# A change to a kernel

A Trainium2 kernel in raw Bass. Each change is traced through the code before it is run; then its result is given, and at the end why.

## The inputs

From the reference program:

~~~python
kernel_name = 'mk_sandwich_d1_jaxref_r4_2397e0'
~~~

The reference program's inputs, by name, type and shape:

~~~text
L0_attn_h_t: float32 [4, 2048, 512]
L0_attn_Wc: float32 [512, 128]
L0_attn_bc: float32 [128]
L0_attn_Wcq: float32 [128, 512]
L0_attn_bcq: float32 [512]
L0_attn_Wqr: float32 [128, 256]
L0_attn_bqr: float32 [256]
L0_attn_Wckv: float32 [512, 128]
L0_attn_bckv: float32 [128]
L0_attn_Wck: float32 [128, 512]
L0_attn_bck: float32 [512]
L0_attn_Wkr: float32 [512, 256]
L0_attn_bkr: float32 [256]
L0_attn_Wv: float32 [128, 512]
L0_attn_bv: float32 [512]
L0_attn_Wo: float32 [512, 512]
L0_attn_bo: float32 [512]
L0_ffn_gate_w: float32 [64, 512]
L0_ffn_gate_up_proj: float32 [64, 512, 384]
L0_ffn_down_proj: float32 [64, 192, 512]
L0_ffn_shared_gate_w: float32 [384, 512]
L0_ffn_shared_up_w: float32 [384, 512]
L0_ffn_shared_down_w: float32 [512, 384]
~~~

## The kernel

This version passes the check below. Parts that the changes do not touch are left out, as marked.

~~~python
from contextlib import ExitStack
import numpy as np
import concourse.bass as bass
from concourse import mybir
F32 = mybir.dt.float32
F32R = mybir.dt.float32r
BF16 = mybir.dt.bfloat16
I32 = mybir.dt.int32
U32 = mybir.dt.uint32
ALU = mybir.AluOpType
ACT = mybir.ActivationFunctionType
AX = mybir.AxisListType
P = 128
T = 4 * 2048
NT = T // P
D = 512
KD = D // P
H = 16
DH = 32
DR = 16
DQ = DH + DR
HS = 64
DC = 128
SCALE = 1.0 / float(np.sqrt(DQ))
E = 64
TOPK = 6
CAP = 128
I = 192
SI = 384
EPS = 1e-5
B4 = 4
NBLK = P // (2 * B4)
BIG = 1.0e30
PI = I // 2
NW = 4
G = 2
GU = SI + E // 2
C_ID, C_TRI, C_NEG, C_IOTA, C_ROW, C_TILE, C_MISS, C_END = np.cumsum([0, P, P, B4, P, 1, 1, 1]).tolist()
def constants():
    c = np.zeros((P, C_END), np.float32)
    p = np.arange(P)
    c[:, C_ID:C_ID + P] = np.eye(P)
    c[:, C_TRI:C_TRI + P] = p[:, None] <= p[None, :]
    c[:, C_NEG:C_NEG + B4] = np.where((p[:, None] // H) % B4 == np.arange(B4), 0.0, -BIG)
    c[:, C_IOTA:C_IOTA + P] = p[None, :]
    c[:, C_ROW] = p
    c[:, C_TILE] = P * p
    c[:, C_MISS] = P - T - p
    return c
class Count:
    def __init__(self, sem, per, total, n=1, place=0):
        self.sem, self.per, self.total, self.n, self.place = sem, per, total, n, place
    def at(self, t, k=None):
        k = self.per if k is None else k
        if not isinstance(t, int):
            return t * (self.per // self.n) + (k - self.place * self.per // self.n)
        m = (t - self.place) // self.n
        return min(max(m * self.per + k, 0) if m >= 0 else 0, self.total // self.n * self.per)
def settle(eng):
    eng.nop(nofuse=True)
def layer_kernel(nc, x, cst, w_lat, b_lat, w_q, b_q, w_ck, b_ck, w_v, b_v, w_o, b_o,
                 w_gu, w_sd, w_eg, w_ed, out):
    x1_d = nc.dram_tensor("x1_scratch", (T, D), F32).ap()
    xf_d = nc.dram_tensor("xf_scratch", (T + CAP, D + E), F32).ap()
    acc_d = [nc.dram_tensor(f"acc_scratch{n}", (T + CAP, D), F32).ap() for n in range(2)]
    h_d = nc.dram_tensor("h_scratch", (T, SI), F32).ap()
    v_d = nc.dram_tensor("v_scratch", (2, P, D), F32).ap()
    o_d = nc.dram_tensor("o_scratch", (2, P, D), F32).ap()
    rank_d = nc.dram_tensor("rank_scratch", (NT, E, P), BF16).ap()
    with ExitStack() as ctx:
        def sb(name, shape, dt=F32):
            return ctx.enter_context(nc.sbuf_tensor(name, shape, dt))
        with ExitStack() as early:
            wlat, wq, wck, wv = (early.enter_context(nc.sbuf_tensor(name, shape, F32R)) for name, shape in (
# ... lines 75 to 77 left out
        w_in = [Count(ctx.enter_context(nc.semaphore(f"w_in{n}")), 32, E, NW, n) for n in range(NW)]
        w1_d = w_eg.rearrange("e (p c) n -> (e p) (c n)", c=KD)
        w2_d = w_ed.rearrange("e (p c) n -> (e p) (c n)", c=2)
        def load_expert(sp, e, place):
            a, b = ((w1_d[e * P:(e + 1) * P, :], w2_d[e * PI:(e + 1) * PI, :]) if isinstance(e, int) else
                    (w1_d[bass.ts(e, P), :], w2_d[bass.ts(e, PI), :]))
            sp.dma_start(w1[:, place].rearrange("p c n -> p (c n)"), a).then_inc(w_in[place].sem, 16)
            sp.dma_start(w2[0:PI, place].rearrange("p c n -> p (c n)"), b).then_inc(w_in[place].sem, 16)
# ... lines 86 to 88 left out
        ranks_in = ctx.enter_context(nc.semaphore("ranks_in"))
# ... lines 90 to 92 left out
def group(ap):
    return ap.rearrange("(g p r) d -> (g p) (r d)", p=P, r=G)
def token_pipeline(nc, x, cst, w_lat, b_lat, w_q, b_q, w_ck, b_ck, w_v, b_v, w_o, b_o, w_gu,
                   x1_d, xf_d, h_d, acc_d, v_d, o_d, rank_d, wlat, wq, wck, wv, load_expert, c, tri, all_ranks, ranks_in):
    ctx = ExitStack()
    with ctx:
        def sb(name, shape, dt=F32):
            return ctx.enter_context(nc.sbuf_tensor(name, shape, dt))
        def sem(name):
            return ctx.enter_context(nc.semaphore(name))
        def count(name, per=1, n=1, place=0):
            return Count(sem(name), per, NT, n, place)
        bank = [ctx.enter_context(nc.psum_tensor(f"bank{n}", [P, 512], F32)) for n in range(2, 8)]
        score_ps = ctx.enter_context(nc.psum_tensor("score_ps", [P, 1024], F32))
        b2, b3, b4, b5, b6, b7 = (b[:] for b in bank)
        s0, s1 = score_ps[:, 0:512], score_ps[:, 512:1024]
        rank_ps = s1[0:E, 0:P]
        ident = c[:, C_ID:C_ID + P]
        mhalf = sb("mhalf", [P, 1])
        wo = sb("wo", [P, 2, KD, D], F32R)
        wgu = sb("wgu", [P, 2, KD, 2 * GU], F32R)
        blat = sb("blat", [P, 512])
        bq = sb("bq", [P, H * DQ])
        bck = sb("bck", [P, D])
        bv = sb("bv", [P, D])
        bo = sb("bo", [P, D])
        xin = sb("xin", [P, 2, D])
        xn = sb("xn", [P, D])
        xT = sb("xT", [P, 2, KD, P], F32R)
        lat = sb("lat", [P, 2 * DC])
        latT = sb("latT", [P, 2, 2, 2, P], F32R)
        q = sb("q", [P, H, HS])
        k = sb("k", [P, 2, H, HS])
        v = sb("v", [P, D])
        vbd = sb("vbd", [P, 2, NBLK, 2, DH])
        qT_all = sb("qT", [P, P, H])
        kT_all = sb("kT", [P, P, H])
        qT, kT = qT_all[0:DQ], kT_all[0:DQ]
        prob = sb("prob", [P, NBLK, B4, H])
        probT = sb("probT", [P, 8, P])
        o = sb("o", [P, D])
        oin = sb("oin", [P, D])
        oT = sb("oT", [P, 2, KD, P], F32R)
        y = sb("y", [P, D])
# ... lines 137 to 153 left out
        srec = sb("srec", [P, NBLK])
        lg = sb("lg", [P, E + 2])
        top = sb("top", [P, 8])
        rep = sb("rep", [P, 8])
        lgr = sb("lgr", [P, E + 2])
        ntop = sb("ntop", [P, 1])
        ex = sb("ex", [P, E])
        esum = sb("esum", [P, 1])
        erec = sb("erec", [P, 1])
        chosen = sb("chosen", [P, E], BF16)
        rank = sb("rank", [E, 2, P], BF16)
        qs, ks = qT_all[:].rearrange("p t h -> p (t h)"), kT_all[:].rearrange("p t h -> p (t h)")
        vs = vbd[:].rearrange("p a n b d -> p (a n b d)")
        ps, pts = prob[:].rearrange("p n t h -> p (n t h)"), probT[:].rearrange("p n t -> p (n t)")
        parts = [(qs[:, 512 * n:512 * n + 512], wlat, n, w_lat[n * P:(n + 1) * P, :]) for n in range(KD)]
        parts += [(ks[:, 0:H * DQ], wq, 0, w_q), (ks[:, 768:1280], wck, 0, w_ck), (ks[:, 1280:1792], wv, 0, w_v)]
        parts += [(vs[:, D * n:D * n + D], wo, n, w_o[n * P:(n + 1) * P, :]) for n in range(KD)]
        parts += [(stage, wgu, n, w_gu[n * P:(n + 1) * P, :])
                  for n, stage in enumerate((ps[:, 0:2 * GU], pts[:, 0:2 * GU], qs[:, 0:2 * GU], qs[:, 1024:1024 + 2 * GU]))]
        SPLIT_BEFORE = {13: 4, 14: 4}
        PART_AT = [-1] * 4 + [0] * 9 + [1] * 2
        consts_in = sem("consts_in")
# ... lines 176 to 179 left out
        part_lo = sem("part_lo")
        scratch_init = sem("scratch_init")
        zeroed = sem("zeroed")
# ... lines 183 to 186 left out
        v_in = [count(f"v_in{n}", 32, 2, n) for n in range(2)]
# ... lines 188 to 215 left out
        a_pT = count("a_pT", 2)
# ... lines 217 to 223 left out
        d_latT = count("d_latT")
        d_oT = count("d_oT")
        d_xfT = count("d_xfT")
        d_y = count("d_y")
        d_lat = count("d_lat", 2)
        d_q = count("d_q", 2)
        d_k = count("d_k")
        d_v = count("d_v")
        d_s = count("d_s", 9)
        d_pv = count("d_pv")
        d_h = count("d_h", 4)
        d_r = count("d_r", 9)
        g_rstd = [count(f"g_rstd{n}", 2) for n in range(3)]
        g_x1 = count("g_x1")
        block = ctx.enter_context(nc.Block())
        FIRST, LOOP, LAST = -2, 8, NT + 6
        REST = NT - 2
        PAIRS = (REST - LOOP) // 2
        assert LOOP + 2 * PAIRS == REST
        def active(t):
            return not isinstance(t, int) or 0 <= t < NT
        def pipeline(eng, iteration):
            for i in range(FIRST, LOOP):
                iteration(i, i % 2)
            with eng.Fori(0, PAIRS) as r:
                for u in range(2):
                    iteration(r * 2 + (LOOP + u), (LOOP + u) % 2)
            for i in range(REST, LAST):
                iteration(i, i % 2)
        def rows(ap, t):
            return ap[t * P:(t + 1) * P, :] if isinstance(t, int) else ap[bass.ts(t, P), :]
        @block.sync
        def _(sp):
# ... lines 257 to 259 left out
            for n, (stage, _, _, src) in enumerate(parts):
                if n in SPLIT_BEFORE:
                    sp.wait_ge(part_lo, SPLIT_BEFORE[n])
                sp.dma_start(stage, src).then_inc(part_in[n], 16)
                if n == KD - 1:
                    sp.dma_start(blat[:], b_lat.partition_broadcast(P)).then_inc(latent_bias_in, 16)
            def load_ranks(a, b):
                sp.dma_start(all_ranks[a:b].rearrange("n e t -> n (e t)"),
                             rank_d[a:b].rearrange("n e t -> n (e t)")).then_inc(ranks_in, 16)
            def iteration(i, par):
                if active(i - 3):
                    sp.wait_ge(d_pv.sem, d_pv.at(i - 3))
                    sp.wait_ge(o_in.sem, o_in.at(i - 5))
                    dst = o_d[1 - par].rearrange("(c g b t) (h d) -> g b (t h) c d", c=8, g=2, b=2, h=H)
                    src = o[:].rearrange("p (c b d) -> p b c d", c=8, b=2)
                    for g in range(2):
                        for b in range(2):
                            sp.dma_start(dst[g, b], src[64 * g:64 * g + 64, b]).then_inc(o_out.sem, 16)
                    sp.wait_ge(o_out.sem, o_out.at(i - 3))
                    sp.wait_ge(pe_oT.sem, pe_oT.at(i - 4))
# ... lines 280 to 284 left out
                if isinstance(i, int) and i == FIRST:
                    sp.wait_ge(zeroed, 2)
                    sp.dma_start(xf_d[T:T + CAP, :], zero[:]).then_inc(scratch_init, 16)
                    for a in acc_d:
# ... lines 289 to 297 left out
                if active(i - 5):
                    for a in acc_d:
                        sp.dma_start(rows(a, i - 5), zero[:, 0:D]).then_inc(acc_out.sem, 16)
                if active(i - 6):
                    sp.wait_ge(a_rank.sem, a_rank.at(i - 6))
                    settle(sp)
                    dst = rank_d[i - 6] if isinstance(i, int) else rank_d[bass.ds(i - 6, 1)].rearrange("o e t -> (o e) t")
                    sp.dma_start(dst, rank[:, par, :]).then_inc(rank_out[par].sem, 16)
                if isinstance(i, int) and i == 1:
                    sp.wait_ge(zeroed, 3)
                if active(i - 1):
                    sp.wait_ge(d_v.sem, d_v.at(i - 1))
                    sp.wait_ge(v_in[1 - par].sem, v_in[1 - par].at(i - 3))
                    sp.dma_start(v_d[1 - par], v[:]).then_inc(v_out.sem, 16)
                    sp.wait_ge(v_out.sem, v_out.at(i - 1))
                    settle(sp)
                    sp.wait_ge(pe_pv.sem, pe_pv.at(i - 3))
                    settle(sp)
                    src = v_d[1 - par].rearrange("(cg b t) (j d) -> b (t j) cg d", cg=NBLK, b=2, j=H)
                    for b in range(2):
                        sp.dma_start(vbd[64 * b:64 * b + 64, 1 - par, :, b, :], src[b]).then_inc(v_in[1 - par].sem, 16)
                if active(i - 5):
                    sp.wait_ge(d_r.sem, d_r.at(i - 5))
                    settle(sp)
                    sp.dma_start(rows(xf_d, i - 5), xf[:, 1 - par, :]).then_inc(xf_out[1 - par].sem, 16)
                    sp.wait_ge(d_h.sem, d_h.at(i - 5))
                    settle(sp)
                    sp.dma_start(rows(h_d, i - 5), h[:]).then_inc(h_out.sem, 16)
                if isinstance(i, int) and i == NT + 2:
                    for n in range(2):
# ... lines 328 to 343 left out
        def _(pe):
            pe.wait_ge(consts_in, 16)
            pe.wait_ge(cast_done, 1)
            def transposes(dst, srcs, done):
                for n, s in enumerate(srcs):
                    last = nc.tensor.transpose(dst[0:s.shape[1], n * P:(n + 1) * P], s, ident)
                last.then_inc(done.sem, 1)
            def product(dst, lhs, rhs, low, t, done):
                for n, (a, b) in enumerate(zip(lhs, rhs)):
                    nc.tensor.matmul(dst, a[:, 0], b[:, 0], start=(n == 0), stop=False)
                    nc.tensor.matmul(dst, a[:, 0], b[:, 1], start=False, stop=False)
                pe.wait_ge(low.sem, low.at(t))
                for n, (a, b) in enumerate(zip(lhs, rhs)):
                    last = nc.tensor.matmul(dst, a[:, 1], b[:, 0], start=False, stop=(n == len(lhs) - 1))
                last.then_inc(done.sem, 1)
            def turn(src, done, n, dst):
                transposes(dst, [src[:, 2 * m:2 * m + 2, :].rearrange("p h d -> p (h d)")
                                 for m in range(4 * n, 4 * n + 4)], done)
            def scores(blocks):
                for blk in blocks:
                    for g in range(2):
                        t0 = (blk // 2) * 16 + g * 8 + (blk % 2) * B4
                        last = nc.tensor.matmul(score_ps[64 * g:64 * g + 64, blk * 64:blk * 64 + 64],
                                                qT[:, t0:t0 + B4, :].rearrange("p t h -> p (t h)"),
                                                kT[:, t0:t0 + B4, :].rearrange("p t h -> p (t h)"),
                                                start=True, stop=True)
                return last
            def iteration(i, par):
# ... lines 372 to 378 left out
                if isinstance(i, int) and i == 0:
                    pe.wait_ge(part_lo, KD)
                if isinstance(i, int) and i == 1:
                    pe.wait_ge(part_lo, KD + 3)
                if isinstance(i, int) and i == 2:
                    pe.wait_ge(part_lo, len(parts))
                if active(i):
                    pe.wait_ge(a_xT.sem, a_xT.at(i))
                    pe.wait_ge(d_q.sem, d_q.at(i - 2))
                    product(b5, [xT[:, :, n, :] for n in range(KD)], [wlat[:, :, n, :] for n in range(KD)], d_xT, i, pe_lat)
                if active(i - 5):
                    pe.wait_ge(d_ln[2].sem, d_ln[2].at(i - 5))
                    pe.wait_ge(a_pT.sem, a_pT.at(i - 3, 1))
                    transposes(s0, [xf[:, 1 - par, n * P:(n + 1) * P] for n in range(KD)], pe_xfT)
                if active(i - 2):
                    pe.wait_ge(d_k.sem, d_k.at(i - 2))
                    pe.wait_ge(d_lat.sem, d_lat.at(i - 2))
                    pe.wait_ge(a_qT.sem, a_qT.at(i - 2, 2))
                    turn(k[:, par], pe_kT, 0, b3)
                    pe.wait_ge(d_xT.sem, d_xT.at(i))
                    turn(k[:, par], pe_kT, 1, b2)
                if active(i - 1):
# ... lines 401 to 408 left out
                            d_xfT, i - 5, pe_gu)
                if active(i - 5):
                    pe.wait_ge(d_pv.sem, d_pv.at(i - 3))
                    product(b4[:, 0:GU], [xfT[:, :, n, :] for n in range(KD)], [wgu[:, :, n, GU:] for n in range(KD)],
                            d_xfT, i - 5, pe_gu)
                if active(i - 2):
                    pe.wait_ge(a_kT.sem, a_kT.at(i - 2))
                    pe.wait_ge(d_xfT.sem, d_xfT.at(i - 5))
                    pe.wait_ge(a_pT.sem, a_pT.at(i - 3))
                    settle(pe)
                    scores(range(0, NBLK // 2)).then_inc(pe_s.sem, 1)
                if active(i - 3):
                    pe.wait_ge(o_in.sem, o_in.at(i - 3))
                    pe.wait_ge(a_kT.sem, a_kT.at(i - 2, 2))
                    transposes(b3, [oin[:, n * P:(n + 1) * P] for n in range(KD)], pe_oT)
                if active(i - 2):
                    pe.wait_ge(a_rank.sem, a_rank.at(i - 6))
                    settle(pe)
                    scores(range(NBLK // 2, NBLK)).then_inc(pe_s.sem, 1)
                if active(i - 1):
                    pe.wait_ge(d_h.sem, d_h.at(i - 5))
# ... lines 430 to 457 left out
                if active(i - 5):
                    pe.wait_ge(d_r.sem, d_r.at(i - 5, 7))
                    pe.wait_ge(a_pT.sem, a_pT.at(i - 2))
                    nc.tensor.matmul(rank_ps, chosen[:], tri[:], start=True, stop=True).then_inc(pe_rank.sem, 1)
                if active(i - 2):
                    pe.wait_ge(a_pT.sem, a_pT.at(i - 2))
                    pe.wait_ge(d_q.sem, d_q.at(i - 1, 1))
                    pe.wait_ge(v_in[par].sem, v_in[par].at(i - 2))
                    settle(pe)
                    for n in range(8):
                        for g in range(2):
                            last = nc.tensor.matmul(b4[64 * g:64 * g + 64, n * 64:n * 64 + 64],
                                                    probT[:, n, 64 * g:64 * g + 64],
                                                    vbd[:, par, 2 * n + g].rearrange("p b d -> p (b d)"),
                                                    start=True, stop=True)
                    last.then_inc(pe_pv.sem, 1)
            pipeline(pe, iteration)
        @block.scalar
        def _(act):
            def split(i):
                for n, (stage, w, m, _) in enumerate(parts):
                    if PART_AT[n] == i:
                        act.wait_ge(part_in[n], 16)
                        nc.scalar.copy(w[:, 0, m, :], stage).then_inc(part_hi, 1)
            def copy(dst, src, done):
                nc.scalar.copy(dst, src).then_inc(done.sem, 1)
            def iteration(i, par):
                def spread(dst, src, done, n):
                    dv = dst.rearrange("p t (m a) -> p a m t", a=2)
                    for a in range(2):
                        copy(dv[:, a, 4 * n:4 * n + 4, :],
                             src[64 * a:64 * a + DQ, :].rearrange("p (m t) -> p m t", t=P), done)
                if isinstance(i, int) and i == 0:
                    for dst, src in ((bq, b_q), (bck, b_ck), (bv, b_v), (bo, b_o)):
                        act.dma_start(dst[:], src.partition_broadcast(P)).then_inc(biases_in, 16)
                if isinstance(i, int) and i in PART_AT:
                    split(i)
                if isinstance(i, int) and i == 2:
                    act.wait_ge(part_lo, len(parts))
                if active(i - 2):
                    act.wait_ge(pe_s.sem, pe_s.at(i - 3))
# ... lines 499 to 548 left out
        def _(dve):
            nc.vector.memset(zero[:], 0.0).then_inc(zeroed, 1)
            nc.vector.memset(q[:], 0.0)
            nc.vector.memset(k[:], 0.0)
# ... lines 553 to 555 left out
            nc.vector.memset(rep[:, 6:7], -1.0e38)
            nc.vector.memset(rep[:, 7:8], -2.0e38).then_inc(zeroed, 1)
            dve.wait_ge(consts_in, 16)
            nc.vector.tensor_copy(tri[:], c[:, C_TRI:C_TRI + P]).then_inc(cast_done, 1)
            dve.wait_ge(zeroed, 2)
            dve.wait_ge(cast_done, 1)
            def split(i):
                for n, (stage, w, m, _) in enumerate(parts):
                    if PART_AT[n] == i:
                        dve.wait_ge(part_hi, n + 1)
                        nc.vector.tensor_tensor(w[:, 1, m, :], stage, w[:, 0, m, :].bitcast(F32),
                                                ALU.subtract).then_inc(part_lo, 1)
            def stats(n, src, t):
                nc.vector.bn_stats(st[n][:], src).then_inc(d_ln[n].sem, 1)
                dve.wait_ge(d_ln[n].sem, d_ln[n].at(t, 1))
                dve.wait_ge(g_rstd[n].sem, g_rstd[n].at(t - 1))
                settle(dve)
                nc.vector.bn_aggr(mv[n][:], st[n][:]).then_inc(d_ln[n].sem, 1)
            def normalise(n, dst, src, t):
                dve.wait_ge(g_rstd[n].sem, g_rstd[n].at(t))
                nc.vector.tensor_scalar(dst, src, mv[n][:, 0:1], rstd[n][:, 0:1], ALU.subtract,
                                        ALU.mult).then_inc(d_ln[n].sem, 1)
            def low_part(dst, src, done):
                nc.vector.tensor_tensor(dst[:, 1].rearrange("p k t -> p (k t)"), src,
                                        dst[:, 0].bitcast(F32).rearrange("p k t -> p (k t)"),
                                        ALU.subtract).then_inc(done.sem, 1)
            def gated(i, n, b):
                dve.wait_ge(a_th.sem, a_th.at(i - 5, n + 1))
                dve.wait_ge(h_out.sem, h_out.at(i - 6))
                nc.vector.scalar_tensor_tensor(th[:, n, :], th[:, n, :], 1.0, b[:, 0:I], ALU.add,
                                               ALU.mult).then_inc(d_h.sem, 1)
                if n == 0:
                    dve.wait_ge(a_gate.sem, a_gate.at(i - 6))
                    dve.wait_ge(d_r.sem, d_r.at(i - 6))
                nc.vector.tensor_copy(lg[:, n * 32:n * 32 + 32], b[:, 2 * I:GU]).then_inc(d_r.sem, 1)
                dve.wait_ge(d_h.sem, d_h.at(i - 5, 2 * n + 1))
                nc.vector.scalar_tensor_tensor(h[:, n * I:(n + 1) * I], th[:, n, :], 0.5, b[:, I:2 * I], ALU.mult,
                                               ALU.mult).then_inc(d_h.sem, 1)
            def iteration(i, par):
                if active(i + 1):
# ... lines 596 to 631 left out
                if active(i - 5):
# ... lines 633 to 635 left out
                    dve.wait_ge(d_r.sem, d_r.at(i - 5, 3))
                    nc.vector.tensor_scalar(ntop[:], top[:, 0:1], -1.0, None, ALU.mult).then_inc(d_r.sem, 1)
                    nc.vector.tensor_copy(rep[:, 0:TOPK], top[:, 0:TOPK]).then_inc(d_r.sem, 1)
                    dve.wait_ge(d_r.sem, d_r.at(i - 5, 5))
# ... lines 640 to 688 left out
                if active(i - 1):
                    dve.wait_ge(pe_k.sem, pe_k.at(i - 1))
                    nc.vector.tensor_tensor(k[:, 1 - par, :, 0:DH], b6[:].rearrange("p (h d) -> p h d", d=DH),
                                            bck[:].rearrange("p (h d) -> p h d", d=DH), ALU.add).then_inc(d_k.sem, 1)
                if active(i - 3):
                    dve.wait_ge(g_x1.sem, g_x1.at(i - 4))
# ... lines 695 to 698 left out
                if active(i - 5):
                    dve.wait_ge(a_gate.sem, a_gate.at(i - 5))
                    nc.vector.reciprocal(erec[:], esum[:]).then_inc(d_r.sem, 1)
                    dve.wait_ge(d_r.sem, d_r.at(i - 5, 8))
                    nc.vector.tensor_scalar(xf[:, 1 - par, D:D + E], ex[:], erec[:, 0:1], None, ALU.mult).then_inc(d_r.sem, 1)
                if active(i - 2):
                    dve.wait_ge(a_exp.sem, a_exp.at(i - 2))
                    nc.vector.tensor_reduce(ssum[:], prob[:].rearrange("p n t h -> p n (t h)"), AX.X,
                                            ALU.add).then_inc(d_s.sem, 1)
                    dve.wait_ge(d_s.sem, d_s.at(i - 2, 8))
                    dve.wait_ge(d_pv.sem, d_pv.at(i - 3))
                    nc.vector.reciprocal(srec[:], ssum[:]).then_inc(d_s.sem, 1)
                if active(i - 2):
                    dve.wait_ge(pe_pv.sem, pe_pv.at(i - 2))
                    dve.wait_ge(o_out.sem, o_out.at(i - 3))
                    dve.wait_ge(d_s.sem, d_s.at(i - 2))
                    nc.vector.tensor_tensor(o[:].rearrange("p (n d) -> p n d", d=DH),
                                            b4[:].rearrange("p (n d) -> p n d", d=DH),
                                            srec[:].unsqueeze(2).broadcast_to([P, NBLK, DH]), ALU.mult).then_inc(d_pv.sem, 1)
            pipeline(dve, iteration)
        @block.gpsimd
        def _(pool):
            pool.wait_ge(zeroed, 2)
            def root(n, t):
                pool.wait_ge(d_ln[n].sem, d_ln[n].at(t, 2))
                settle(pool)
                nc.gpsimd.tensor_scalar(ve[n][:], mv[n][:, 1:2], EPS, None, ALU.add).then_inc(g_rstd[n].sem, 1)
                pool.wait_ge(g_rstd[n].sem, g_rstd[n].at(t, 1))
                nc.gpsimd.tensor_tensor(rstd[n][:], ve[n][:], mhalf[:], ALU.pow).then_inc(g_rstd[n].sem, 1)
            def iteration(i, par):
                if active(i + 1):
                    root(0, i + 1)
                if active(i - 4):
                    root(2, i - 4)
                if isinstance(i, int) and i == 0:
                    pool.wait_ge(part_lo, 11)
                    nc.gpsimd.memset(vbd[:], 0.0).then_inc(zeroed, 1)
                if active(i - 3):
                    root(1, i - 3)
                    pool.wait_ge(d_ln[1].sem, d_ln[1].at(i - 3))
                    pool.wait_ge(xres_in.sem, xres_in.at(i - 3))
                    pool.wait_ge(x1_out.sem, x1_out.at(i - 4))
                    pool.wait_ge(d_ln[2].sem, d_ln[2].at(i - 4))
                    nc.gpsimd.tensor_tensor(x1[:], yn[:], xres[:], ALU.add).then_inc(g_x1.sem, 1)
            pipeline(pool, iteration)
def experts_and_norm(nc, w1, w2, w_in, load_expert, xf_d, h_d, acc_d, x1_d, w_sd, out, c, tri, rank, ranks_in):
    with ExitStack() as ctx:
        def sb(name, shape, dt=F32):
            return ctx.enter_context(nc.sbuf_tensor(name, shape, dt))
        def count(name, per=1, n=1, place=0):
            return Count(ctx.enter_context(nc.semaphore(name)), per, E, n, place)
        rowsT_ps, hidT_ps, out_ps, ends_ps = (ctx.enter_context(nc.psum_tensor(f"e_ps{n}", [P, 512], F32))[:]
                                             for n in range(4))
        gu_bank = [ctx.enter_context(nc.psum_tensor(f"e_gu{n}", [P, 512], F32))[:] for n in range(2)]
        gu_ps = [b[:, 0:2 * I] for b in gu_bank]
        find_ps = [ctx.enter_context(nc.psum_tensor(f"e_find{n}", [P, 256], F32))[:] for n in range(2)]
# ... lines 755 to 782 left out
        NR = 8
# ... lines 784 to 790 left out
        setup = ctx.enter_context(nc.semaphore("setup"))
# ... lines 792 to 808 left out
        def tiles(name, per=1):
            return Count(ctx.enter_context(nc.semaphore(name)), per, NT)
        def groups(name, per=1, n=1, place=0):
            return Count(ctx.enter_context(nc.semaphore(name)), per, NG, n, place)
        NG = NT // G
        wsd_in = ctx.enter_context(nc.semaphore("wsd_in"))
        wsd_hi = ctx.enter_context(nc.semaphore("wsd_hi"))
        wsd_lo = ctx.enter_context(nc.semaphore("wsd_lo"))
        ready = ctx.enter_context(nc.semaphore("f_ready"))
# ... lines 818 to 830 left out
        FIRST, LOOP, LAST = -5, 6, E + 1
        ROUNDS = (E - 5 - LOOP) // NW
        REST = LOOP + ROUNDS * NW
        assert REST + 5 <= E
        def active(e):
            return not isinstance(e, int) or 0 <= e < E
        def pipeline(eng, iteration):
            for j in range(FIRST, LOOP):
                iteration(j, j % NW)
            with eng.Fori(0, ROUNDS) as r:
                for u in range(NW):
                    iteration(r * NW + (LOOP + u), (LOOP + u) % NW)
            for j in range(REST, LAST):
                iteration(j, j % NW)
        def ring(eng, body):
            for u in range(NR):
                body(u, u)
            with eng.Fori(1, NG // NR - 1) as r:
                for u in range(NR):
                    body(r * NR + u, u)
            for u in range(NR):
                body(NG - NR + u, u)
        def rows(ap, t):
            return ap[t * P:(t + 1) * P, :] if isinstance(t, int) else ap[bass.ts(t, P), :]
        @block.sync
        def _(sp):
            with sp.Fori(1, E // NW) as r:
                for u in range(NW):
                    sp.wait_ge(e_out.sem, e_out.at((r - 1) * NW + u))
                    settle(sp)
                    load_expert(sp, r * NW + u, u)
            def load_hidden(g, u):
                sp.dma_start(hid_rows[:, u], rows(group(h_d), g)).then_inc(h_in[u].sem, 16)
            def load_residual(g, u):
                sp.dma_start(res[:, u], rows(group(x1_d), g)).then_inc(res_in[u].sem, 16)
            def load_routed(g, u):
                for dst, a in zip((acc[:, u], acc2[u]), acc_d):
                    sp.dma_start(dst, rows(group(a[0:T, :]), g)).then_inc(acc_in[u].sem, 16)
            sp.dma_start(wsd_raw[:], w_sd.rearrange("(c p) n -> p c n", p=P)).then_inc(wsd_in, 16)
            for u in range(NR):
                load_hidden(u, u)
                load_residual(u, u)
            for n in range(2):
                sp.wait_ge(added[n].sem, added[n].at(E - 2 + n))
            for u in range(NR):
                load_routed(u, u)
            def refill(g, u):
                if not isinstance(g, int) or g + NR < NG:
                    sp.wait_ge(p_hT.sem, p_hT.at(g * 2 + 1))
                    settle(sp)
                    load_hidden(g + NR, u)
                    sp.wait_ge(g_sum.sem, g_sum.at(g))
                    settle(sp)
                    load_routed(g + NR, u)
                    sp.wait_ge(out_done[u].sem, out_done[u].at(g))
                    settle(sp)
                    load_residual(g + NR, u)
            ring(sp, refill)
        @block.tensor
        def _(pe):
            pe.wait_ge(ranks_in, 32)
            nc.tensor.matmul(ends_ps[0:NT, 0:E], tri[0:NT, 0:NT], rank[:, :, P - 1], start=True, stop=True).then_inc(setup, 1)
            def of(ap, e):
                return ap[:, e, :] if isinstance(e, int) else ap[:, bass.ds(e, 1), :].rearrange("n o t -> n (o t)")
            def iteration(j, place):
                par = place % 2
                if active(j):
# ... lines 898 to 900 left out
                    for n in range(KD):
                        last = nc.tensor.matmul(gu_ps[par], xgT[:, par, n, :], w1[:, place, n, :],
                                                start=(n == 0), stop=(n == KD - 1))
                    last.then_inc(e_gu.sem, 1)
                if active(j - 1):
                    pe.wait_ge(ed_h.sem, ed_h.at(j - 1))
                    pe.wait_ge(ea_hT.sem, ea_hT.at(j - 2))
                    for n in range(2):
                        last = nc.tensor.transpose(hidT_ps[0:PI, n * P:(n + 1) * P],
                                                   hid[:, 1 - par, :].rearrange("p (i c) -> p c i", c=2)[:, n, :],
                                                   ident)
                    last.then_inc(e_hT.sem, 1)
                if active(j + 1):
                    pe.wait_ge(x_got[(place + 1) % NW].sem, x_got[(place + 1) % NW].at(j + 1))
                    pe.wait_ge(ea_xT.sem, ea_xT.at(j))
                    for n in range(KD):
                        last = nc.tensor.transpose(rowsT_ps[:, n * P:(n + 1) * P],
                                                   xg[:, (place + 1) % NW, 0:D].rearrange("p (i c) -> p c i", c=KD)[:, n, :],
                                                   ident)
                    last.then_inc(e_xT.sem, 1)
                if active(j - 1):
                    pe.wait_ge(ea_hT.sem, ea_hT.at(j - 1))
                    pe.wait_ge(ea_out.sem, ea_out.at(j - 2))
                    for n in range(2):
                        last = nc.tensor.matmul(out_ps, hidT[:, n, :], w2[0:PI, (place - 1) % NW, n, :],
                                                start=(n == 0), stop=(n == 1))
                    last.then_inc(e_out.sem, 1)
                if active(j + 4):
                    pe.wait_ge(ed_sel.sem, ed_sel.at(j + 4))
                    pe.wait_ge(ed_idx.sem, ed_idx.at(j + 2))
                    nc.tensor.matmul(find_ps[par][:, 0:P], sel[:], of(rank, j + 4), start=True, stop=True)
                    nc.tensor.matmul(find_ps[par][:, P:P + 3], sel[:], of(base, j + 4), start=True,
                                     stop=True).then_inc(e_find.sem, 1)
            pipeline(pe, iteration)
            def turn(g, u, n):
                pe.wait_ge(h_in[u].sem, h_in[u].at(g))
                pe.wait_ge(v_hT.sem, v_hT.at(g * 2 + (n - 2)))
                for m in range(SI // P):
                    last = nc.tensor.transpose(hT_ps[n][:, m * P:(m + 1) * P],
                                               hid_rows[:, u, n * SI + m * P:n * SI + (m + 1) * P], ident)
                last.then_inc(p_hT.sem, 1)
            def down(g, n):
                pe.wait_ge(s_hT.sem, s_hT.at(g * 2 + n))
                pe.wait_ge(v_y.sem, v_y.at(g * 2 + (n - 2), 1))
                for m in range(SI // P):
                    nc.tensor.matmul(sh_ps[n], hT[:, n, 0, m, :], wsd[:, 0, m, :], start=(m == 0), stop=False)
                    nc.tensor.matmul(sh_ps[n], hT[:, n, 0, m, :], wsd[:, 1, m, :], start=False, stop=False)
                pe.wait_ge(v_hT.sem, v_hT.at(g * 2 + n))
                for m in range(SI // P):
                    last = nc.tensor.matmul(sh_ps[n], hT[:, n, 1, m, :], wsd[:, 0, m, :], start=False,
                                            stop=(m == SI // P - 1))
                last.then_inc(p_sh.sem, 1)
            def body(g, u):
                turn(g, u, 1)
                down(g, 0)
                if not isinstance(g, int) or g + 1 < NG:
                    turn(g + 1, (u + 1) % NR, 0)
                down(g, 1)
# ... lines 959 to 964 left out
        def _(act):
            def iteration(j, place):
                par = place % 2
                if active(j - 1):
                    act.wait_ge(e_hT.sem, e_hT.at(j - 1))
                    act.wait_ge(e_out.sem, e_out.at(j - 2))
                    nc.scalar.copy(hidT[:].rearrange("p c s -> p (c s)"), hidT_ps[0:PI, 0:2 * P]).then_inc(ea_hT.sem, 1)
                if active(j + 1):
                    act.wait_ge(e_xT.sem, e_xT.at(j + 1))
                    act.wait_ge(e_gu.sem, e_gu.at(j - 1))
                    nc.scalar.copy(xgT[:, 1 - par].rearrange("p k s -> p (k s)"), rowsT_ps).then_inc(ea_xT.sem, 1)
                if active(j - 1):
                    act.wait_ge(e_out.sem, e_out.at(j - 1))
                    act.wait_ge(added[1 - par].sem, added[1 - par].at(j - 1 - NW))
                    nc.scalar.copy(eo[:, (place - 1) % NW, :], out_ps).then_inc(ea_out.sem, 1)
                if active(j):
                    act.wait_ge(e_gu.sem, e_gu.at(j))
                    act.wait_ge(ed_h.sem, ed_h.at(j - 2))
                    nc.scalar.activation(tanh[:, par, :], gu_ps[par][:, 0:I], ACT.Tanh, scale=0.5).then_inc(ea_tanh.sem, 1)
                if isinstance(j, int) and j == E - 1:
                    act.wait_ge(wsd_in, 16)
                    nc.scalar.copy(wsd[:, 0], wsd_raw[:]).then_inc(wsd_hi, 1)
            pipeline(act, iteration)
            def high_part(g, n):
                act.wait_ge(p_hT.sem, p_hT.at(g * 2 + n))
                act.wait_ge(p_sh.sem, p_sh.at(g * 2 + (n - 2)))
                nc.scalar.copy(hT[:, n, 0].rearrange("p k t -> p (k t)"), hT_ps[n][:, 0:SI]).then_inc(s_hT.sem, 1)
            def normalise(g, u):
                act.wait_ge(roots.sem, roots.at(g))
                settle(act)
                for n in range(G):
                    dst = acc[:, u, n * D:(n + 1) * D]
                    nc.scalar.activation(dst, dst, ACT.Identity, bias=shift[:, u % 2, n:n + 1],
                                         scale=rstd[:, u % 2, n:n + 1]).then_inc(a_norm.sem, 1)
            def store(g, u):
                act.wait_ge(g_sum.sem, g_sum.at(g))
                settle(act)
                act.dma_start(rows(group(out), g), res[:, u]).then_inc(out_done[u].sem, 16)
            def body(g, u):
                high_part(g, 1)
                if not isinstance(g, int) or g + 1 < NG:
                    high_part(g + 1, 0)
                if not isinstance(g, int) or g > 0:
                    normalise(g - 1, (u - 1) % NR)
                if not isinstance(g, int) or g > 1:
                    store(g - 2, (u - 2) % NR)
            high_part(0, 0)
            ring(act, body)
            normalise(NG - 1, NR - 1)
            for g in range(NG - 2, NG):
                store(g, g % NR)
            for u in range(NR):
                act.wait_ge(out_done[u].sem, out_done[u].at(NG - NR + u))
        @block.vector
        def _(dve):
# ... lines 1020 to 1028 left out
            def column(ap, e):
                return ap[:, e:e + 1] if isinstance(e, int) else ap[:, bass.ds(e, 1)]
            def iteration(j, place):
# ... lines 1032 to 1041 left out
                if active(j):
                    dve.wait_ge(x_got[place].sem, x_got[place].at(j))
                    dve.wait_ge(ed_h.sem, ed_h.at(j - 1))
                    nc.vector.tensor_scalar(gate[:, par:par + 1], column(xg[:, place, D:D + E], j), 0.5, None,
                                            ALU.mult).then_inc(ed_gate.sem, 1)
                    dve.wait_ge(ea_tanh.sem, ea_tanh.at(j))
                    nc.vector.scalar_tensor_tensor(tanh[:, par, :], tanh[:, par, :], 1.0, gu_ps[par][:, 0:I],
                                                   ALU.add, ALU.mult).then_inc(ed_h.sem, 1)
                    dve.wait_ge(ed_h.sem, ed_h.at(j, 1))
                    dve.wait_ge(ed_gate.sem, ed_gate.at(j))
                    dve.wait_ge(e_hT.sem, e_hT.at(j - 2))
                    nc.vector.scalar_tensor_tensor(hid[:, par, :], tanh[:, par, :], gate[:, par:par + 1],
                                                   gu_ps[par][:, I:], ALU.mult, ALU.mult).then_inc(ed_h.sem, 1)
                if active(j + 4):
                    at = find_ps[par]
# ... lines 1057 to 1060 left out
                    nc.vector.tensor_scalar(miss[:], at[:, P + 2:P + 3], -1.0, miss_at, ALU.add,
                                            ALU.mult).then_inc(ed_idx.sem, 1)
                    dve.wait_ge(ed_idx.sem, ed_idx.at(j + 4, 1))
                    nc.vector.tensor_scalar(at[:, 0:P], at[:, 0:P], left[:, 0:1], None, ALU.is_le).then_inc(ed_idx.sem, 1)
# ... lines 1065 to 1069 left out
                if active(j + 5):
# ... lines 1071 to 1075 left out
                    nc.vector.scalar_tensor_tensor(sel[:], iota[0:NT], column(end[:], j + 5), sel[:],
                                                   ALU.is_lt, ALU.mult).then_inc(ed_sel.sem, 1)
                if isinstance(j, int) and j == E - 1:
                    dve.wait_ge(wsd_hi, 1)
                    nc.vector.tensor_tensor(wsd[:, 1], wsd_raw[:], wsd[:, 0].bitcast(F32), ALU.subtract).then_inc(wsd_lo, 1)
            pipeline(dve, iteration)
            def low_part(g, n):
                dve.wait_ge(s_hT.sem, s_hT.at(g * 2 + n))
                nc.vector.tensor_tensor(hT[:, n, 1].rearrange("p k t -> p (k t)"), hT_ps[n][:, 0:SI],
                                        hT[:, n, 0].bitcast(F32).rearrange("p k t -> p (k t)"),
                                        ALU.subtract).then_inc(v_hT.sem, 1)
# ... lines 1087 to 1100 left out
            def body(g, u):
                low_part(g, 1)
                total(g, u, 0)
                if not isinstance(g, int) or g + 1 < NG:
                    low_part(g + 1, 0)
                total(g, u, 1)
# ... lines 1107 to 1109 left out
        def _(pool):
            def iteration(j, place):
                par = place % 2
                if active(j + 3):
                    pool.wait_ge(ed_gidx.sem, ed_gidx.at(j + 3))
                    pool.wait_ge(e_xT.sem, e_xT.at(j - 1))
                    pool.wait_ge(ed_gate.sem, ed_gate.at(j - 1))
                    settle(pool)
                    nc.gpsimd.indirect_dma_start(xg[:, (place + 3) % NW, :], None, xf_d, bass.IndirectOffsetOnAxis(
                        gidx[:, (place + 3) % NW, :].bitcast(U32), 0)).then_inc(x_got[(place + 3) % NW].sem, 16)
                if active(j - 1):
                    pool.wait_ge(ea_out.sem, ea_out.at(j - 1))
                    pool.wait_ge(ed_sidx.sem, ed_sidx.at(j - 1))
                    pool.wait_ge(added[1 - par].sem, added[1 - par].at(j - 3))
                    settle(pool)
                    nc.gpsimd.indirect_dma_start(acc_d[1 - par], bass.IndirectOffsetOnAxis(
                        sidx[:, (place - 1) % NW, :].bitcast(U32), 0), eo[:, (place - 1) % NW, :], None,
                        compute_op=ALU.add).then_inc(added[1 - par].sem, 16)
            pipeline(pool, iteration)
            for n in range(2):
                pool.wait_ge(added[n].sem, added[n].at(E - 2 + n))
            pool.wait_ge(ready, 1)
            def invert(g, u):
                k = u % 2
                pool.wait_ge(v_y.sem, v_y.at(g * 2 + 1))
                pool.wait_ge(a_norm.sem, a_norm.at(g - 2))
                settle(pool)
                nc.gpsimd.tensor_scalar(ve[:], mv[:, k, :, 1], EPS, None, ALU.add).then_inc(roots.sem, 1)
                pool.wait_ge(roots.sem, roots.at(g, 1))
                nc.gpsimd.tensor_tensor(rstd[:, k], ve[:], mhalf[:], ALU.pow).then_inc(roots.sem, 1)
                pool.wait_ge(roots.sem, roots.at(g, 2))
                nc.gpsimd.tensor_tensor(shift[:, k], mv[:, k, :, 0], rstd[:, k], ALU.mult).then_inc(roots.sem, 1)
                pool.wait_ge(roots.sem, roots.at(g, 3))
                settle(pool)
                nc.gpsimd.tensor_scalar(shift[:, k], shift[:, k], -1.0, None, ALU.mult).then_inc(roots.sem, 1)
            def residual(g, u):
                pool.wait_ge(res_in[u].sem, res_in[u].at(g))
                for n in range(G):
                    pool.wait_ge(a_norm.sem, a_norm.at(g, n + 1))
                    settle(pool)
                    r = res[:, u, n * D:(n + 1) * D]
                    nc.gpsimd.tensor_tensor(r, acc[:, u, n * D:(n + 1) * D], r, ALU.add).then_inc(g_sum.sem, 1)
            def body(g, u):
                if not isinstance(g, int) or g > 0:
                    residual(g - 1, (u - 1) % NR)
                invert(g, u)
            ring(pool, body)
            residual(NG - 1, NR - 1)
def kernel(**inputs):
# ... lines 1159 to 1161 left out
    at, ff = (lambda n: a["L0_attn_" + n]), (lambda n: a["L0_ffn_" + n])
# ... lines 1163 to 1177 left out
    args = [nc.dram_tensor(n, v.shape, mybir.dt.from_np(v.dtype), kind="ExternalInput").ap() for n, v in arrays.items()]
    out = nc.dram_tensor("out", (T, D), F32, kind="ExternalOutput").ap()
# ... lines 1180 to 1183 left out
~~~

## The check

Each version is built for the chip and then run in the instruction-level simulator with its race detector on. The run must end, and the outputs must be finite and agree with the reference within bounds. A version can fail by a data race, a semaphore race, a deadlock, NaN or inf, wrong values, a read of memory that it has not written, or a refusal by the build. The simulator fills memory that was never written with NaN and refuses most reads of bytes that still belong to an earlier tile. The race detector takes semaphore waits and drains, with what follows from them, as order. Queue order serves between TensorE's matmuls and transposes, except in the row-tile case below; on another engine it does not order a compute instruction's write after an earlier compute instruction's read, whatever the distance. It also counts as data races, when nothing orders them, two engines on one PSUM bank and 32-partition quadrant, reads included; two matmuls from different row tiles of one tiling mode into one bank and quadrant; and two Pool instructions in which different Q7 cores both read or both write the same 16 partitions, the cores being counted from each operand's start partition. A wait on an engine's compute instruction covers its earlier compute instructions. Most reads of SBUF or PSUM bytes last written under another tensor's name are refused, padding included.

## Change 1, to the kernel above

~~~diff
--- before.py
+++ after.py
@@ -107,6 +107,7 @@
         b2, b3, b4, b5, b6, b7 = (b[:] for b in bank)
         s0, s1 = score_ps[:, 0:512], score_ps[:, 512:1024]
         rank_ps = s1[0:E, 0:P]
+        pv_ps = (b4[:, 0:256], s0[:, 0:256])
         ident = c[:, C_ID:C_ID + P]
         mhalf = sb("mhalf", [P, 1])
         wo = sb("wo", [P, 2, KD, D], F32R)
@@ -124,7 +125,8 @@
         q = sb("q", [P, H, HS])
         k = sb("k", [P, 2, H, HS])
         v = sb("v", [P, D])
-        vbd = sb("vbd", [P, 2, NBLK, 2, DH])
+        v_all = sb("vbd", [P, 4 * D])
+        vbd = v_all[:, 0:2 * D].rearrange("p (a n d) -> p a n d", a=2, d=DH)
         qT_all = sb("qT", [P, P, H])
         kT_all = sb("kT", [P, P, H])
         qT, kT = qT_all[0:DQ], kT_all[0:DQ]
@@ -163,7 +165,7 @@
         chosen = sb("chosen", [P, E], BF16)
         rank = sb("rank", [E, 2, P], BF16)
         qs, ks = qT_all[:].rearrange("p t h -> p (t h)"), kT_all[:].rearrange("p t h -> p (t h)")
-        vs = vbd[:].rearrange("p a n b d -> p (a n b d)")
+        vs = v_all[:]
         ps, pts = prob[:].rearrange("p n t h -> p (n t h)"), probT[:].rearrange("p n t -> p (n t)")
         parts = [(qs[:, 512 * n:512 * n + 512], wlat, n, w_lat[n * P:(n + 1) * P, :]) for n in range(KD)]
         parts += [(ks[:, 0:H * DQ], wq, 0, w_q), (ks[:, 768:1280], wck, 0, w_ck), (ks[:, 1280:1792], wv, 0, w_v)]
@@ -230,7 +232,7 @@
         d_k = count("d_k")
         d_v = count("d_v")
         d_s = count("d_s", 9)
-        d_pv = count("d_pv")
+        d_pv = count("d_pv", 2)
         d_h = count("d_h", 4)
         d_r = count("d_r", 9)
         g_rstd = [count(f"g_rstd{n}", 2) for n in range(3)]
@@ -304,7 +306,7 @@
                     dst = rank_d[i - 6] if isinstance(i, int) else rank_d[bass.ds(i - 6, 1)].rearrange("o e t -> (o e) t")
                     sp.dma_start(dst, rank[:, par, :]).then_inc(rank_out[par].sem, 16)
                 if isinstance(i, int) and i == 1:
-                    sp.wait_ge(zeroed, 3)
+                    sp.wait_ge(part_lo, KD + 3 + KD)
                 if active(i - 1):
                     sp.wait_ge(d_v.sem, d_v.at(i - 1))
                     sp.wait_ge(v_in[1 - par].sem, v_in[1 - par].at(i - 3))
@@ -315,7 +317,7 @@
                     settle(sp)
                     src = v_d[1 - par].rearrange("(cg b t) (j d) -> b (t j) cg d", cg=NBLK, b=2, j=H)
                     for b in range(2):
-                        sp.dma_start(vbd[64 * b:64 * b + 64, 1 - par, :, b, :], src[b]).then_inc(v_in[1 - par].sem, 16)
+                        sp.dma_start(vbd[64 * b:64 * b + 64, 1 - par], src[b]).then_inc(v_in[1 - par].sem, 16)
                 if active(i - 5):
                     sp.wait_ge(d_r.sem, d_r.at(i - 5))
                     settle(sp)
@@ -388,7 +390,7 @@
                     product(b5, [xT[:, :, n, :] for n in range(KD)], [wlat[:, :, n, :] for n in range(KD)], d_xT, i, pe_lat)
                 if active(i - 5):
                     pe.wait_ge(d_ln[2].sem, d_ln[2].at(i - 5))
-                    pe.wait_ge(a_pT.sem, a_pT.at(i - 3, 1))
+                    pe.wait_ge(d_pv.sem, d_pv.at(i - 3))
                     transposes(s0, [xf[:, 1 - par, n * P:(n + 1) * P] for n in range(KD)], pe_xfT)
                 if active(i - 2):
                     pe.wait_ge(d_k.sem, d_k.at(i - 2))
@@ -465,11 +467,13 @@
                     pe.wait_ge(v_in[par].sem, v_in[par].at(i - 2))
                     settle(pe)
                     for n in range(8):
-                        for g in range(2):
-                            last = nc.tensor.matmul(b4[64 * g:64 * g + 64, n * 64:n * 64 + 64],
-                                                    probT[:, n, 64 * g:64 * g + 64],
-                                                    vbd[:, par, 2 * n + g].rearrange("p b d -> p (b d)"),
-                                                    start=True, stop=True)
+                        for b in range(2):
+                            for g in range(2):
+                                h = (b + g) % 2
+                                last = nc.tensor.matmul(pv_ps[h][64 * g:64 * g + 64, n * DH:n * DH + DH],
+                                                        probT[64 * h:64 * h + 64, n, 64 * g:64 * g + 64],
+                                                        vbd[64 * h:64 * h + 64, par, 2 * n + g],
+                                                        start=True, stop=True)
                     last.then_inc(pe_pv.sem, 1)
             pipeline(pe, iteration)
         @block.scalar
@@ -712,9 +716,11 @@
                     dve.wait_ge(pe_pv.sem, pe_pv.at(i - 2))
                     dve.wait_ge(o_out.sem, o_out.at(i - 3))
                     dve.wait_ge(d_s.sem, d_s.at(i - 2))
-                    nc.vector.tensor_tensor(o[:].rearrange("p (n d) -> p n d", d=DH),
-                                            b4[:].rearrange("p (n d) -> p n d", d=DH),
-                                            srec[:].unsqueeze(2).broadcast_to([P, NBLK, DH]), ALU.mult).then_inc(d_pv.sem, 1)
+                    for b in range(2):
+                        nc.vector.tensor_tensor(o[:].rearrange("p (n b d) -> p b n d", b=2, d=DH)[:, b],
+                                                pv_ps[b].rearrange("p (n d) -> p n d", d=DH),
+                                                srec[:].rearrange("p (n b) -> p b n", b=2)[:, b].unsqueeze(2).broadcast_to(
+                                                    [P, NBLK // 2, DH]), ALU.mult).then_inc(d_pv.sem, 1)
             pipeline(dve, iteration)
         @block.gpsimd
         def _(pool):
@@ -730,9 +736,6 @@
                     root(0, i + 1)
                 if active(i - 4):
                     root(2, i - 4)
-                if isinstance(i, int) and i == 0:
-                    pool.wait_ge(part_lo, 11)
-                    nc.gpsimd.memset(vbd[:], 0.0).then_inc(zeroed, 1)
                 if active(i - 3):
                     root(1, i - 3)
                     pool.wait_ge(d_ln[1].sem, d_ln[1].at(i - 3))
~~~

### Trace

1. The hunks, in order.
 - `pv_ps = (b4[:, 0:256], s0[:, 0:256])` names two half-bank outputs, in banks b4 and s0.
 - `vbd` becomes a view of `v_all`, a [P, 2048] fp32 tensor; the view covers columns 0 to 1023.
 - `vs` is now all of `v_all`.
 - `d_pv` counts 2 per tile.
 - Sync at i == 1 waits `part_lo` 11 instead of `zeroed` 3.
 - The v DMA destination is `vbd[64*b:64*b+64, 1-par]`.
 - The PE transposes into s0 wait `d_pv.at(i-3)` instead of `a_pT.at(i-3, 1)`.
 - The PV product becomes 32 matmuls with K = 64, M = 64, N = 32.
 - DVE scales `o` in two instructions.
 - Pool loses the `vbd` memset and its `part_lo` wait.

2. Shapes and space. The old `vbd` held 2*16*2*32 = 2048 floats per partition, and `v_all` holds 4*512 = 2048, so nothing grows. The view splits 1024 as a=2, n=16, d=32. `src[b]` is (t j)=64, cg=16, d=32, matching the [64,16,32] destination. Partitions come from dim 0 only. The four `wo` stages use `vs[:, D*n:D*n+D]`, ending at column 2048, in bounds.

3. Arithmetic. Formerly rows 64b to 64b+63 of `vbd` were nonzero only in columns b*32 to b*32+31, so output column n*64+b*32+d was the sum over rows 64b..64b+63 of probT times v. The new matmul takes rows 64h to 64h+63 and block 2n+g, and puts the sum at column n*32+d of `pv_ps[h]`. At n=7, g=1, h=1 that is vbd block 15 and columns 224 to 255 of s0. DVE puts `pv_ps[b]` into `o` as (n b d), index (2n+b)*32+d, as before. `srec` as (n b) selects the same 2n+b. All (h,g) pairs occur: b=0 gives h=0 with g=0 and h=1 with g=1; b=1 gives the other two.

4. Are the operands legal? `probT[64h:...]` and `vbd[64h:...]` both start at partition 0 or 64, and the output at 0 or 64. Each output lies in one bank. DVE has one PSUM input and one SBUF input and writes SBUF, within the rule of one PSUM tensor input per VectorE instruction. The 2-D `srec` slice is unsqueezed and broadcast to [128,8,32], equal to the other operands.

5. Do two row tiles meet in one bank? The Trainium skill, on PSUM, says TensorE writes from different row tiles into one bank and quadrant collide. Row tile h=0 writes only b4 and h=1 only s0, so within the loop they never share. Each `start=True` clears bits over its bank and quadrants, but nothing accumulates across these matmuls.

6. `last.then_inc(pe_pv.sem, 1)` sits on the last matmul, in b4. Does it cover those in s0? The skill's TensorE page states that concurrent tiles complete in program order and one increment on the last is sound. The check also counts a wait as covering earlier instructions.

7. The v bytes. With the memset gone, who writes what PE reads? For tile 0 (sync i=1, par=1) two DMAs fill slot 0 on partitions 0-63 and 64-127, all 16*32 columns, and `v_in[0]` reaches 32. PE at i=2 waits `v_in[0].at(0)` = 32. Tile 1 fills slot 1 likewise. Every byte read has been written, under the one name "vbd".

8. Staging. Parts 7 to 10 stage `wo` in `vs`. Tile 0's v DMA must follow both readers. DVE's subtract for part n waits `part_hi` n+1 and increments `part_lo`; 4+3+4 = 11 covers parts 0 to 10 and, through `part_hi`, ACT's copies. That is the 11 Pool used. Parts 4 to 12 are handled at iteration 0, so 11 does not need sync's iteration 1. The sync stream's split waits for parts 13 and 14 ask only for 4. No cycle appears.

9. `zeroed` now ends at 2 on the printed lines. The printed waits ask for 2 (sync, DVE, Pool); the one for 3 is replaced. Other uses, if any, are left out.

10. `d_pv` counts. For tile 0, `at` gives 2; tile 1 gives 4; in the loop `t*2+2`. For a negative tile it gives 0. Printed uses take the full count: sync before storing `o`, PE before b4 and s0, DVE before `srec`. Sync therefore sees both halves of `o`. The second DVE write touches other columns, and both follow the `o_out.at(i-3)` wait.

11. s0 before PV. At i, scores 0 to 7 for tile i-2 were written there. The old `a_pT.at(i-3, 1)` guard on s0 indicates that the first probability transposes also pass through s0, though the writing lines are left out. PE waits `a_pT.at(i-2)`, both copies, before PV, so ACT's reads are over. That wait also separates the h=1 writes from the earlier row-tile-0 score matmuls.

12. s0 after PV, middle trip i=20. PV(18) writes s0 and DVE reads it. At i=21 the xf transposes wait `d_pv.at(18)`, the new line, before writing s0. Scores(19) come later on the same queue. Both the reader and the row-tile change are ordered. The removed a_pT wait is covered: PE waited for `a_pT.at(18)` at i=20.

13. Warm-up, i=3 and i=4. `active(i-5)` is false, so that `d_pv` wait is absent, yet `scores(range(0, NBLK // 2))` writes s0 at i=3 after PV(0) at i=2. Its own waits are a_kT(1), d_xfT(-2)=0 and a_pT(0). Does anything earlier cover DVE's d_pv(0)? The `o_in.at(0)` wait comes too late. But `product(b5, ..., d_xT, i, pe_lat)` waits `d_xT.at(3)`, and it is repeated before `turn(k[:, par], pe_kT, 1, b2)`. If DVE makes low xT(3) in its iteration 3, it follows PV(0)'s scaling at the end of iteration 2, and the wait covers it.

14. The DVE line for d_xT is left out. Printed facts favour iteration i: `root(0, i+1)` runs in Pool's iteration i, so xn(3) is normalised around iteration 2 and transposed after. The parallel path runs `root(2, i-4)` in one iteration and transposes xf(i-5) in PE's next. This is support rather than a closing line; i=4 rests on d_xT(4) likewise.

15. Tail. PV(63) runs at i=65. At i=66 the xf transposes wait `d_pv.at(63)` = 128. At i=67 and 68 the wait stays met. No scores follow i=65.

16. Can the earlier `d_pv.at(i-3)` wait hang PE? DVE's PV(i-3) needs pe_pv(i-3), the last PE work of iteration i-1, `o_out.at(i-4)` from sync iteration i-1, and d_s. The b4 product already waited for the same value later in the iteration. The printed lines show no dependence on the work between.

17. Weighing. Layout, arithmetic, staging and counts close. The riskiest new access is scores(1) into s0 at i=3 against DVE's read of PV(0); the line closing it is the `d_xT.at(i)` wait, provided the unseen producer stands in DVE iteration i. If that fails, a PSUM data race comes first. The forecast is a pass.

Verdict before the run: it passes the check (chance of passing: 77 in 100).

### Result

The version failed with a data race.

~~~text
PsumBankConflict: PSUM bank conflict (core 0): PE WRITE(score_ps) and the earlier DVE READ(score_ps) both use PSUM bank 6, partitions 0-31, and nothing orders them: the earlier instruction is DVE instruction #68 and engine PE is only synchronized with DVE instructions through #64.
Prior Instruction I-4236 : DVE TensorTensor out=[dt.float32@o_set+32:[[512, 128], [64, 8], [1, 32]]] in=[dt.float32@score_ps_set:[[1024, 128], [1, 256]], dt.float32@srec_set+1:[[16, 128], [2, 8], [0, 32]]] op=AluOpType.mult  update:S[d_pv]++1
Current Instruction I-989 :  PE Matmult out=[dt.float32@score_ps_set:[[1024, 64], [1, 64]]] in=[dt.float32@kT_set:[[2048, 48], [1, 64]], dt.float32@qT_set:[[2048, 48], [1, 64]]] start_tensor_calc=True stop_tensor_calc=True tile_size=(64, 64) tile_position=(0, 0) 
~~~

## Trying a fix

Step 13 found this pair: PE's `score_ps` matmul in bank 6 against DVE #68's `o` scaling, with PE synchronized only through #64. Its hoped-for `d_xT.at(i)` cover likely falls short. The first-half scores need `d_pv.at(i - 3)` directly, also without `active(i - 5)`.

~~~diff
--- before.py
+++ after.py
@@ -418,4 +418,5 @@
                     pe.wait_ge(d_xfT.sem, d_xfT.at(i - 5))
                     pe.wait_ge(a_pT.sem, a_pT.at(i - 3))
+                    pe.wait_ge(d_pv.sem, d_pv.at(i - 3))
                     settle(pe)
                     scores(range(0, NBLK // 2)).then_inc(pe_s.sem, 1)
~~~

At i=3 the wait asks for 2, at i=4 for 4, so both DVE reads of the previous product precede the scores. At i=2 it asks for 0. From i=5 the xf transposes already wait for the same value, so a deadlock is unlikely: its producers belong to the previous iteration. The second-half scores use s1. The remaining risk is a left-out warm-up writer of s0 or a left-out use of `zeroed`. Chance of passing: 87 in 100.

The patched version passed the check.

The run confirms that the added wait removes the conflict and shows no deadlock; the patched version was not run on a chip. It cures the fault and keeps all of the change. The overlap that it takes away, of the first-half scores with the previous tile's scaling at i = 3 and 4, is the fault itself. The same wait added ahead of `if active(i - 5):`, under `active(i - 2)`, should serve too (not run), as long as the wait of the xf transposes stays for the tail. The message shows that `d_xT.at(i)` falls short; why it does rests on left-out lines.

## Why change 1 failed

The rule is that a TensorE write and a VectorE read in one PSUM bank and quadrant collide unless ordered; the Trainium skill's PSUM page says so. Before the change DVE read the PV product from `b4` alone, ACT was likely the last reader of `s0`, and `a_pT.at(i - 3)` guarded the scores. A chip that overlaps them could raise the error, or give DVE scores instead of PV sums (not run).

The trace in hindsight. Step 13 asked exactly the right question, then closed it on `d_xT.at(3)`, on the condition that DVE makes that low part in its iteration 3. Step 14 called this support, not a closing line, yet step 17 still forecast a pass. The run refutes the cover.

Printed code pointed the other way from step 14's reading that DVE makes the low part of xT(i) in iteration i. DVE's iteration opens with `if active(i + 1):`, and Pool runs `root(0, i + 1)` in the same iteration. Work for tile i + 1 thus likely comes before the PV scaling, which is the last block of DVE's iteration. A wait on tile 3's xT then says nothing of that scaling. The `d_k.at(i - 2)` wait is no help either: k of tile 1 is written in DVE iteration 2, ahead of the scaling.

Step 12 holds for i = 21, but its cover begins only at i = 5. Steps 3, 8 and 10, on arithmetic, staging and counts, hold. Step 16's reasoning carries over to the patched version: the wait on the previous tile's scaling does not hang PE.

To carry over. When a PSUM bank gets a new last reader, check that each later writer of that bank is ordered after that reader, by a wait on it or on something that follows it, in the warm-up trips too, where a wait under another stage's `active` condition is missing; a wait on an early step of the reader's iteration does not cover its last instruction.
